# A change to a kernel

A Trainium2 kernel in raw Bass. Each change is traced through the code before it is run; then its result is given, and at the end why.

## The inputs

From the reference program:

~~~python
kernel_name = 'mk_seq_postln_d4_jaxref_r8_6eb67b'
~~~

The reference program's inputs, by name, type and shape:

~~~text
L0_attn_x: float32 [16, 256, 128]
L0_attn_Wq: float32 [128, 128]
L0_attn_bq: float32 [128]
L0_attn_Wk: float32 [128, 128]
L0_attn_bk: float32 [128]
L0_attn_Wv: float32 [128, 128]
L0_attn_bv: float32 [128]
L0_attn_Wo: float32 [128, 128]
L0_attn_bo: float32 [128]
L0_ffn_router_w: float32 [128, 8]
L0_ffn_w1: float32 [8, 128, 512]
L0_ffn_b1: float32 [8, 512]
L0_ffn_w2: float32 [8, 512, 128]
L0_ffn_b2: float32 [8, 128]
L1_attn_W: float32 [384, 128]
L1_attn_b: float32 [384]
L1_ffn_W_r: float32 [128, 128]
L1_ffn_W_k: float32 [128, 128]
L1_ffn_W_v: float32 [128, 128]
L1_ffn_mu_r: float32 [128]
L1_ffn_mu_k: float32 [128]
L2_attn_Wq: float32 [128, 128]
L2_attn_Wk: float32 [128, 128]
L2_attn_Wv: float32 [128, 128]
L2_attn_Wo: float32 [128, 128]
L2_ffn_W_r: float32 [128, 128]
L2_ffn_W_k: float32 [128, 128]
L2_ffn_W_v: float32 [128, 128]
L2_ffn_mu_r: float32 [128]
L2_ffn_mu_k: float32 [128]
L3_attn_W_q: float32 [128, 64]
L3_attn_W_k: float32 [128, 64]
L3_attn_W_v: float32 [128, 64]
L3_attn_W_o: float32 [64, 128]
L3_ffn_gate_w: float32 [16, 128]
L3_ffn_w1: float32 [16, 128, 512]
L3_ffn_w2: float32 [16, 512, 128]
~~~

## The kernel

This version passes the check below. Parts that the changes do not touch are left out, as marked.

~~~python
from contextlib import ExitStack
import numpy as np
import concourse.bass as bass
from concourse import mybir
P = 128
D = 128
SEQS = 16
S = 256
TILES = SEQS * S // P
HEADS = 16
DH = D // HEADS
SLOTS = 4
EPS = 1e-5
E0 = 8
# ... lines 15 to 18 left out
GROUPS0 = 2 * SEQS + E0 - 1
# ... lines 20 to 35 left out
class Seq:
    def __init__(self, n, slot, least, turn):
        self.n, self.slot, self.least, self.turn = n, slot, least, turn
    def back(self, k):
        return self.n - (k if isinstance(self.n, int) else min(k, self.least))
# ... lines 41 to 54 left out
class Norm:
    def __init__(self, sb, sem, name):
        def slots(what, shape):
            return [sb(f"{what}{name}{i}", shape) for i in range(SLOTS)]
        self.res, self.res_sb = slots("res", [P, 2, D]), sem("res_sb" + name)
# ... lines 60 to 66 left out
def wait(eng, sem, n):
    if isinstance(n, int) and n <= 0:
        return
    eng.wait_ge(sem, n)
# ... lines 71 to 73 left out
def post_norm_stack(nc, x, mats, cols, rows, router0, pack0,
                    w_l3, wo_l3, gate, pack3, out):
    with ExitStack() as ctx:
# ... lines 77 to 101 left out
        res, res_sb, ln_x = every.res, every.res_sb, every.ln_x
        zero_col = sb("zero_col", [P, 1])
        xr = [sb(f"xr{i}", [P, 2, 2, RW]) for i in range(SLOTS)]
        xrt = [sb(f"xrt{i}", [P, S]) for i in range(2)]
        EM = max(E0, E3)
        NG = GROUPS0 + 1
        LD = 64
        rw0 = sb("rw0", [P, E0])
# ... lines 110 to 114 left out
        base0 = sb("base0", [P, 2, E0])
# ... lines 116 to 141 left out
        with ExitStack() as mem:
# ... lines 143 to 149 left out
            ob = sb("ob", [P, 4, S], F32, mem)
            rc = [sb(f"rc{i}", [P, 2, HEADS], F32, mem) for i in range(2)]
            on = [sb(f"on{i}", [P, 2, D], F32, mem) for i in range(2)]
            ont = [sb(f"ont{i}", [P, S], F32, mem) for i in range(2)]
# ... lines 154 to 157 left out
        p0 = psum("p0", [P, 512])
        p1 = psum("p1", [P, 512])
        pt = psum("pt", [P, 2, 512])
        pm = psum("pm", [P, 2, 512])
        po = psum("po", [P, 2, 512])
# ... lines 163 to 179 left out
        parts_sb = sem("parts_sb")
# ... lines 181 to 190 left out
        pv_ps = sem("pv_ps")
        o_sb = sem("o_sb")
        ot_ps = sem("ot_ps")
# ... lines 194 to 197 left out
        ont_sb = sem("ont_sb")
        y_ps = sem("y_ps")
        xb_sb = sem("xb_sb")
# ... lines 201 to 205 left out
        xrt_ps, xrt_sb = sem("xrt_ps"), sem("xrt_sb")
        SPLITS = 16 * (2 * len(PAIRS) + 1)
        def mat(name):
            return wm[:, MATS.index(name), :]
# ... lines 210 to 213 left out
        def load_x(sp, q, done, normed):
# ... lines 215 to 223 left out
            wait_apart(sp, xt_ps, done + q.back(3), passed)
            sp.dma_start(xs[q.slot][:, :, 0:D], xg[:, bass.ds(2 * q.n, 2), :]).then_inc(x_loaded[q.slot], 16)
        def transpose_x(pe, q, done):
            pe.wait_ge(x_loaded[q.slot], 16 * (done // SLOTS + q.turn + 1))
            pe.transpose(p0[:, 0:P], xs[q.slot][:, 0, 0:D], ident[:, :])
            pe.transpose(p0[:, P:S], xs[q.slot][:, 1, 0:D], ident[:, :]).then_inc(xt_ps, 1)
        def copy_xt(act, q, done):
            act.wait_ge(xt_ps, done + q.n + 1)
            nc.scalar.copy(xt[q.slot][:, 1:1 + S], p0[:, 0:S]).then_inc(xt_sb, 1)
        def norm_stats(dve, q, done, of=None):
            of = of or every
            dve.wait_ge(of.res_sb, done + q.n + 1)
            for t in range(2):
                nc.vector.bn_stats(of.st[q.slot][:, t, :], of.res[q.slot][:, t, :]).then_inc(of.ln_st, 1)
            for t in range(2):
                wait_apart(dve, of.ln_st, 2 * (done + q.n) + 1 + t, passed)
                nc.vector.bn_aggr(of.mv[q.slot][:, t, :], of.st[q.slot][:, t, :]).then_inc(of.ln_mv, 1)
        def norm_rstd(pool, q, done, of=None):
            of = of or every
            wait_apart(pool, of.ln_mv, 2 * (done + q.n + 1), passed)
            nc.gpsimd.tensor_scalar(of.ve[q.slot][:, :, :], of.mv[q.slot][:, :, 1:2], EPS, None,
                                    ALU.add).then_inc(of.ln_ve, 1)
            pool.wait_ge(of.ln_ve, done + q.n + 1)
            nc.gpsimd.tensor_tensor(of.rstd[q.slot][:, :, :], of.ve[q.slot][:, :, :],
                                    half[:, :].unsqueeze(2), ALU.pow).then_inc(of.ln_rs, 1)
        def norm_apply(dve, q, done, of=None):
            of = of or every
            dve.wait_ge(of.ln_rs, done + q.n + 1)
            for t in range(2):
                nc.vector.tensor_scalar(xg[:, bass.ds(2 * q.n + t, 1), :], of.res[q.slot][:, t:t + 1, :],
                                        of.mv[q.slot][:, t, 0:1], of.rstd[q.slot][:, t, :],
                                        ALU.subtract, ALU.mult).then_inc(of.ln_x, 1)
# ... lines 256 to 261 stand in the diff
                    load_x(sp, q, g, n)
                if (q := at(3)):
                    sp.wait_ge(mt_sb, a + q.n + 1)
                    for of_pair in range(2):
                        r = HALF * of_pair + MAX_AT
                        sp.dma_start(qs[q.slot][r:r + 2 * DH + 1:DH, :, :],
                                     mt[q.slot % 2][3 * HP * of_pair:3 * HP * (of_pair + 1), :]).then_inc(mrows[q.slot], 16)
                if (q := at(1)):
                    if a == 0:
                        sp.wait_ge(consts_v, CONSTS_V)
                    sp.wait_ge(stack_zero, SLOTS * (1 if a == 0 else 2))
                    wait_apart(sp, ts_ps, 16 * (a + q.back(3)), passed)
                    sp.dma_start(qs[q.slot][MAX_AT::DH, :, :].rearrange("r h k -> r (h k)"),
                                 zt[:, 0:S // 2].bitcast(BF16)).then_inc(stacked[q.slot], 16)
                    for part in range(3):
                        wait_apart(sp, parts_sb, 3 * (a + q.n) + part + 1, passed)
                        for r, of in enumerate(PAIRS):
                            for i, stack in enumerate((qs, ks)):
                                if of[i] == part:
                                    sp.dma_start(stack[q.slot][r::DH, :, :].rearrange("r h k -> r (h k)"),
                                                 parts[q.slot % 2][:, part, i, :]).then_inc(stacked[q.slot], 16)
                if routed and (q := at(5)):
                    wait_apart(sp, ln_x, 2 * (n + q.n + 1), passed)
                    wait_apart(sp, scattered[q.slot], 64 * q.turn, passed)
                    for c in range(2):
                        sp.dma_start(xr[q.slot][:, c, :, 0:D], xg[:, bass.ds(2 * q.n, 2), :]
                                     ).then_inc(xr_loaded[q.slot], 16)
            sweep(sp, 6, step, lead=SLOTS if routed else 0)
# ... lines 290 to 294 left out
        def heads_tensor(pe, a, g, causal, layer, routed):
            def half(stack, q, g, at_head):
                return stack[q.slot][HALF * g:HALF * g + HALF, at_head, :]
            def scores(qt, jt, qm, jm, u):
# ... lines 299 to 310 left out
                if causal:
                    at_q, at_k = qtile * P, ktile * P
                    rows_m, rows_t = slice(HALF * gm, HALF * gm + HALF), slice(HALF * gt, HALF * gt + HALF)
# ... lines 314 to 332 left out
                    if qt:
                        keys = half(ks, qt, gt, 2 * bt + e)[:, ktile * P:ktile * P + P]
                        queries = half(qs, qt, gt, 2 * bt + e)
                        k0, k1 = (ktile * P, ktile * P + P) if causal else (0, S)
                        last_t = pe.matmul(theirs[:, e * S + k0:e * S + k1], keys, queries[:, k0:k1],
                                           start=not causal, stop=e == 1 or not causal)
                if causal:
                    for e in range(2):
                        if qm and qtile == 1:
                            keys = half(ks, qm, gm, 2 * bm + e)
                            queries = half(qs, qm, gm, 2 * bm + e)
                            last_m = pe.matmul(mine[:, e * S:e * S + P], queries[:, P:S], keys[:, 0:P],
                                               start=True, stop=True)
                        if qt and ktile == 0:
                            keys = half(ks, qt, gt, 2 * bt + e)
                            queries = half(qs, qt, gt, 2 * bt + e)
                            last_t = pe.matmul(theirs[:, e * S + P:e * S + S], keys[:, 0:P], queries[:, P:S],
                                               start=True, stop=True)
                if qm:
                    last_m.then_inc(ms_ps, 1)
                if qt:
                    last_t.then_inc(ts_ps, 1)
            def times_v(q, j):
                b, kt = j // 2, j % 2
# ... lines 357 to 363 stand in the diff
                    last = pe.matmul(po[32 * i:32 * i + 32, b // 2, c0 + lo:c0 + S],
                                     va[q.slot][:, kt, 4 * b + i, :], ex[j % 2][:, i, lo:S],
                                     start=(kt == 0), stop=(kt == 1))
                last.then_inc(pv_ps, 1)
            def between(at, j, u):
                if (j, u) == (0, 0) and (q := at(0)):
# ... lines 370 to 387 stand in the diff
                if (j, u) in ((2, 1), (3, 1)) and (q := at(0)):
                    pe.wait_ge(parts_sb, 3 * (a + q.n) + j - 1)
                    pe.matmul(p1[:, :], minus_id[:, :], parts[q.slot % 2][:, j - 2, :, :].rearrange("p i k -> p (i k)"),
                              start=False, stop=j == 3, skip_group_check=True).then_inc(split_ps, 1)
                if (j, u) == (1, 1) and (q := at(2)):
                    if at(0):
                        pe.wait_ge(xt_sb, g + at(0).n + 1)
                    elif at(2):
                        pe.wait_ge(v_sb, 2 * (a + at(2).n + 1))
                    wait_apart(pe, m_parts, 4 * (a + q.n + 1), passed)
                    for t in range(2):
                        last = pe.transpose(p0[0:6 * HP, S:2 * S].bitcast(BF16)[:, t * P:t * P + P],
                                            mp[q.slot % 2][:, t, :, :, :].rearrange("p g c h -> p (g c h)"),
                                            ident16[:, :])
                    last.then_inc(mt_ps, 1)
                if (j, u) == (2, 0) and (q := at(1)):
                    if at(2):
                        pe.wait_ge(mt_sb, a + at(2).n + 1)
                    for t in range(2):
                        last = pe.matmul(p0[:, t * P:t * P + P], xt[q.slot][:, 1 + t * P:1 + t * P + P],
                                         mat(f"v{layer}"), start=True, stop=True)
                    last.then_inc(v_ps, 1)
                if routed and (j, u) == (3, 1) and (q := at(5)):
                    if at(1):
                        pe.wait_ge(v_sb, 2 * (a + at(1).n + 1))
                    elif at(2):
                        pe.wait_ge(mt_sb, a + at(2).n + 1)
                    if at(4):
                        pe.wait_ge(ont_sb, a + at(4).n + 1)
                    if at(7):
                        pe.wait_ge(rank_sb, at(7).n + 1)
                    pe.wait_ge(xr_loaded[q.slot], 32 * (q.turn + 1))
# ... lines 420 to 441 stand in the diff
                            pe.wait_ge(rank_sb, at(6).n + 1)
# ... lines 443 to 449 stand in the diff
                            pe.wait_ge(res_sb, n_of(layer) + at(4).n + 1)
                        if at(1):
                            pe.wait_ge(v_sb, 2 * (a + at(1).n + 1))
                        if at(0):
                            pe.wait_ge(parts_sb, 3 * (a + at(0).n + 1))
                    for b in range(4):
                        last = pe.transpose((p0, p1)[u][:, b * P:b * P + P], ob[:, b, u * P:u * P + P], ident[:, :])
                    if u == 1:
                        last.then_inc(ot_ps, 1)
                if (j, u) == (7, 1) and (q := at(3)):
                    pe.wait_ge(o_nrm, 2 * (a + q.n + 1))
                    for t in range(2):
                        last = pe.transpose(p0[:, t * P:t * P + P], on[q.slot % 2][:, t, :], ident[:, :])
                    last.then_inc(ont_ps, 1)
            def step(at):
                for j in range(8):
                    for u in range(2):
                        scores(at(2) if j >= T0 else at(3), (j - T0) % 8, at(1) if j >= M0 else at(2), (j - M0) % 8, u)
                        between(at, j, u)
                    if (q := at(2) if j >= V0 else at(3)):
                        times_v(q, (j - V0) % 8)
            sweep(pe, 8 if routed else 5, step)
        def n_of(layer):
            return 0 if layer == 0 else 3 * SEQS
        def heads_scalar(act, a, g, causal, routed):
            def exps(q, j):
                wait(act, pv_ps, 8 * (a + q.n) + j - 1)
                lo = P if causal and j % 2 else 0
                for u in range(2):
                    act.wait_ge(ts_ps, 16 * (a + q.n) + 2 * j + u + 1)
                    nc.scalar.activation(ex[j % 2][:, :, :].rearrange("p (e g) k -> p g e k", g=2)[:, 1 - u, :, lo:S],
                                         pt[:, u, :].rearrange("p (b k) -> p b k", k=S)[:, :, lo:S],
# ... lines 482 to 491 stand in the diff
                    if j == 0 and (q := at(0)):
                        copy_xt(act, q, g)
                    if j == 1 and (q := at(2)):
                        act.wait_ge(mt_ps, a + q.n + 1)
                        wait(act, ts_ps, 16 * (a + q.back(1)))
                        nc.scalar.copy(mt[q.slot % 2][:, :], p0[0:6 * HP, S:2 * S].bitcast(BF16)[:, 0:S]
                                       ).then_inc(mt_sb, 1)
                    if 1 <= j <= 3 and (q := at(0)):
                        if j == 1:
                            act.wait_ge(qk_ps, a + q.n + 1)
                            if (old := at(2)):
                                act.wait_ge(stacked[old.slot], SPLITS * (a // SLOTS + old.turn + 1))
                        else:
                            act.wait_ge(split_ps, 2 * (a + q.n) + j - 1)
                        to = parts[q.slot % 2][:, j - 1, :, :]
                        if a == 0:
                            nc.scalar.activation(to[:, 0, :], p1[:, 0:S], ACT.Identity, bias=bias[:, 0:1])
                            nc.scalar.activation(to[:, 1, :], p1[:, S:2 * S], ACT.Identity, bias=bias[:, 1:2]
                                                 ).then_inc(parts_sb, 1)
                        else:
                            nc.scalar.copy(to, p1[:, :].rearrange("p (i k) -> p i k", i=2)).then_inc(parts_sb, 1)
                    if j == 7 and (q := at(3)):
                        act.wait_ge(ont_ps, a + q.n + 1)
                        wait(act, y_ps, a + q.back(1))
                        nc.scalar.copy(ont[q.slot % 2][:, :], p0[:, 0:S]).then_inc(ont_sb, 1)
                    if routed and j == 3 and (q := at(5)):
                        act.wait_ge(xrt_ps, q.n + 1)
                        wait(act, lg_ps, q.back(1))
                        nc.scalar.copy(xrt[q.slot % 2][:, :], p0[:, 0:S]).then_inc(xrt_sb, 1)
                    if routed and j == 4 and (q := at(6)):
                        exp_gaps(act, q, 0, E0)
            sweep(act, 7 if routed else 5, step, lead=1 if routed else 0)
        def heads_vector(dve, a, n, causal, layer, routed):
            def row_max(q, j):
                b, qt = j // 2, j % 2
                if j == 0:
                    wait(dve, m_parts, 4 * (a + q.back(1)))
                hi = P if causal and qt == 0 else S
                for u in range(2):
                    dve.wait_ge(ms_ps, 16 * (a + q.n) + 2 * j + u + 1)
                    nc.vector.tensor_reduce(mx[q.slot % 2][:, qt, u, 2 * b:2 * b + 2],
                                            pm[:, u, :].rearrange("p (b k) -> p b k", k=S)[:, :, 0:hi],
                                            AX.X, ALU.max).then_inc(ms_max, 1)
            def split_max(q):
                s = q.slot % 2
                k = 4 * (a + q.n)
                dve.wait_ge(ms_max, 16 * (a + q.n + 1))
                wait(dve, mt_ps, a + q.back(1))
                nc.vector.tensor_scalar(mp[s][:, :, :, 0, :], mx[s][:, :, :, :], -1.0, None,
                                        ALU.mult).then_inc(m_parts, 1)
                dve.wait_ge(m_parts, k + 1)
                nc.vector.scalar_tensor_tensor(mr[s][:, :, :, :], mx[s][:, :, :, :], -1.0, mp[s][:, :, :, 0, :],
                                               ALU.mult, ALU.subtract).then_inc(m_parts, 1)
                dve.wait_ge(m_parts, k + 2)
                nc.vector.tensor_copy(mp[s][:, :, :, 1, :], mr[s][:, :, :, :]).then_inc(m_parts, 1)
                dve.wait_ge(m_parts, k + 3)
                nc.vector.tensor_tensor(mp[s][:, :, :, 2, :], mr[s][:, :, :, :], mp[s][:, :, :, 1, :],
                                        ALU.subtract).then_inc(m_parts, 1)
            def step(at):
# ... lines 551 to 560 stand in the diff
                                                    ALU.add).then_inc(res_sb, 1)
# ... lines 562 to 570 stand in the diff
                        for t in range(2):
                            v = p0[:, t * P:t * P + P].rearrange("p (h d) -> p h d", h=HEADS)
                            dst = va[q.slot][:, t, :, 0:DH]
                            if layer == 0:
                                nc.vector.tensor_tensor(dst, v, row("bv0").rearrange("p (h d) -> p h d", h=HEADS),
                                                        ALU.add).then_inc(v_sb, 1)
                            else:
                                nc.vector.tensor_copy(dst, v).then_inc(v_sb, 1)
                    if j == 6 and (q := at(3)):
                        dve.wait_ge(ot_ps, a + q.n + 1)
                        for t, bank in ((0, p0), (1, p1)):
                            o = bank[:, :].rearrange("p (h d) -> p h d", d=32)
                            r = rc[q.slot % 2][:, t, :]
                            if layer == 2:
                                nc.vector.tensor_scalar(r.unsqueeze(2), o[:, :, DH:DH + 1], 1e-12, None,
                                                        ALU.max).then_inc(o_rc, 1)
                                dve.wait_ge(o_rc, 2 * q.n + t + 1)
                                nc.vector.reciprocal(r, r).then_inc(o_rc2, 1)
                            else:
                                nc.vector.reciprocal(r.unsqueeze(2), o[:, :, DH:DH + 1]).then_inc(o_rc2, 1)
                        for t, bank in ((0, p0), (1, p1)):
                            dve.wait_ge(o_rc2, 2 * (a + q.n) + t + 1)
                            o = bank[:, :].rearrange("p (h d) -> p h d", d=32)
                            nc.vector.tensor_tensor(on[q.slot % 2][:, t, :].rearrange("p (h d) -> p h d", h=HEADS),
# ... lines 595 to 609 stand in the diff
        def heads_pool(pool, a, n, layer, routed):
# ... lines 611 to 618 stand in the diff
                    scatter(pool, q, 0, xr[q.slot][:, 0], xs0)
                if layer == 0 and (q := at(2)):
                    pool.wait_ge(x_first, 16)
                    pool.wait_ge(x_in, 16)
                    pool.wait_ge(rows_sb, SPREAD)
                    wait(pool, res_sb, q.back(3))
                    for t in range(2):
                        ins = nc.gpsimd.tensor_tensor(xb[q.slot][:, t:t + 1, :], xg[:, bass.ds(2 * q.n + t, 1), :],
                                                      row("bo0").unsqueeze(1), ALU.add)
# ... lines 628 to 633 stand in the diff
            kq = [sb(f"kq{i}", [P, 2, S], F32, mem) for i in range(2)]
            v1 = [sb(f"v1_{i}", [P, 2, D], F32, mem) for i in range(2)]
            vn = [sb(f"vn{i}", [P, 2, D], F32, mem) for i in range(2)]
            e1 = [sb(f"e1_{i}", [P, 2, S], F32, mem) for i in range(2)]
            m1 = [sb(f"m1_{i}", [P, 2], F32, mem) for i in range(2)]
            nb1 = [sb(f"nb1_{i}", [P, 2], F32, mem) for i in range(2)]
            sum1 = [sb(f"sum1_{i}", [P, 2], F32, mem) for i in range(2)]
            inv1 = [sb(f"inv1_{i}", [P, 2], F32, mem) for i in range(2)]
        kq_ps, kq_sb, v1_ps, v1_sb = sem("kq_ps"), sem("kq_sb"), sem("v1_ps"), sem("v1_sb")
        s1_ps, s1_nb, e1_sb = sem("s1_ps"), sem("s1_nb"), sem("e1_sb")
        inv1_sb, vn_sb, y1_ps = sem("inv1_sb"), sem("vn_sb"), sem("y1_ps")
        def single_tensor(pe, g, n):
            def step(at):
                if (q := at(0)):
                    wait(pe, xt_sb, g + q.n)
                    transpose_x(pe, q, g)
                at = behind(at, 1)
                if (q := at(3)):
                    s = q.slot % 2
                    pe.wait_ge(vn_sb, 2 * (q.n + 1))
                    wait(pe, res_sb, n + q.back(1))
                    for i in range(2):
                        for t in range(2):
                            last = pe.matmul((po0, po1)[s][:, i * P:i * P + P], e1[s][:, t, i * P:i * P + P],
                                             vn[s][:, t, :], start=(t == 0), stop=(t == 1))
                    last.then_inc(y1_ps, 1)
                if (q := at(1)):
                    s = q.slot % 2
                    pe.wait_ge(kq_sb, 2 * (q.n + 1))
                    wait(pe, e1_sb, 2 * q.back(1))
# ... lines 664 to 667 left out
                if (q := at(0)):
# ... lines 669 to 671 left out
                    pe.matmul(p1[:, 0:S], mat("q1"), xq, start=True, stop=True)
                    pe.matmul(p1[:, S:2 * S], mat("k1"), xq, start=True, stop=True).then_inc(kq_ps, 1)
                    wait(pe, v1_sb, q.n)
                    for t in range(2):
                        last = pe.matmul(pt0[:, t * P:t * P + P], xq[:, t * P:t * P + P], mat("v1"),
# ... lines 677 to 679 left out
        def single_scalar(act, g):
            def step(at):
# ... lines 682 to 684 left out
                if (q := at(1)):
                    s = q.slot % 2
                    act.wait_ge(s1_nb, 2 * q.n + 2)
                    wait(act, y1_ps, q.back(1))
# ... lines 689 to 692 left out
                if (q := at(0)):
                    act.wait_ge(kq_ps, q.n + 1)
                    wait(act, s1_ps, q.back(1))
                    for i, b in enumerate(("bq1", "bk1")):
                        nc.scalar.activation(kq[q.slot % 2][:, i, :], p1[:, i * S:i * S + S], ACT.Identity,
                                             bias=col(b)).then_inc(kq_sb, 1)
            sweep(act, 6, step)
        def single_vector(dve, n):
            def step(at):
# ... lines 702 to 719 left out
                if (q := at(0)):
                    s = q.slot % 2
                    dve.wait_ge(v1_ps, q.n + 1)
                    wait(dve, vn_sb, 2 * (q.back(1)))
# ... lines 724 to 732 left out
        def add_x(dve, q, bank):
            nc.vector.tensor_tensor(res[q.slot][:, :, :], bank[:, 0:S].rearrange("p (t d) -> p t d", t=2),
                                    xg[:, bass.ds(2 * q.n, 2), :], ALU.add).then_inc(res_sb, 1)
# ... lines 736 to 744 left out
        def mixing_tensor(pe, a, g, layer):
            def step(at):
# ... lines 747 to 750 left out
                if (q := at(1)):
# ... lines 752 to 754 left out
                    for t in range(2):
                        last = pe.matmul(p1[:, t * P:t * P + P], mix[s][:, 0, t * P:t * P + P], mat(f"r{layer}"),
# ... lines 757 to 759 left out
                    pe.matmul(pt0[:, 0:S], mat(f"m{layer}"), mix[s][:, 1, :], start=True, stop=True).then_inc(k_ps, 1)
                if (q := at(2)):
                    pe.wait_ge(ka_sb, a + q.n + 1)
                    wait(pe, gv_sb, a + q.n)
                    for t in range(2):
                        last = pe.matmul(pt1[:, t * P:t * P + P], ka[q.slot % 2][:, t * P:t * P + P],
                                         mat(f"w{layer}"), start=True, stop=True)
                    last.then_inc(vf_ps, 1)
            sweep(pe, 5, step)
        def mixing_scalar(act, a, g, layer):
            def step(at):
                if (q := at(0)):
                    copy_xt(act, q, g)
                    act.wait_ge(xt_sb, g + q.n + 1)
                    wait(act, mix_sb, 2 * (a + q.back(1)))
                    for c in range(2):
                        nc.scalar.mul(before[q.slot % 2][:, c, :], xt[q.slot][:, 0:S],
                                      omu[:, 2 * layer - 2 + c:2 * layer - 1 + c]).then_inc(before_sb, 1)
                at = behind(at, 1)
                if (q := at(1)):
                    act.wait_ge(r_ps, a + q.n + 1)
                    nc.scalar.activation(rs[q.slot][:, :, :], p1[:, 0:S].rearrange("p (t d) -> p t d", t=2),
                                         ACT.Sigmoid).then_inc(r_sb, 1)
                    act.wait_ge(k_ps, a + q.n + 1)
                    wait(act, ka_sb, a + q.back(1))
                    nc.scalar.activation(kr[q.slot % 2][:, :], pt0[:, 0:S], ACT.Relu).then_inc(kr_sb, 1)
            sweep(act, 5, step)
        def mixing_vector(dve, a, g, n, layer):
            def step(at):
                at = behind(at, 1)
                if (q := at(0)):
                    s = q.slot % 2
                    wait(dve, k_ps, a + q.back(1))
                    for c, mu in ((0, "mr"), (1, "mk")):
                        dve.wait_ge(before_sb, 2 * (a + q.n) + 1 + c)
                        nc.vector.scalar_tensor_tensor(mix[s][:, c, :], xt[q.slot][:, 1:1 + S],
                                                       col(f"{mu}{layer}"), before[s][:, c, :],
# ... lines 797 to 799 left out
                if (q := at(2)):
# ... lines 801 to 805 left out
                    nc.vector.tensor_tensor(res[q.slot][:, :, :], gv[s][:, :, :], xg[:, bass.ds(2 * q.n, 2), :],
                                            ALU.add).then_inc(res_sb, 1)
                    norm_stats(dve, q, n)
            sweep(dve, 5, step)
        def mixing_pool(pool, a, n):
            def step(at):
                at = behind(at, 1)
                if (q := at(1)):
                    s = q.slot % 2
                    pool.wait_ge(kr_sb, a + q.n + 1)
                    wait(pool, vf_ps, a + q.back(1))
                    nc.gpsimd.tensor_tensor(ka[s][:, :], kr[s][:, :], kr[s][:, :], ALU.mult).then_inc(ka_sb, 1)
                if (q := at(2)):
                    norm_rstd(pool, q, n)
            sweep(pool, 5, step)
        def norm_pool(pool, n, lags, lag):
            def step(at):
                if (q := at(lag)):
                    norm_rstd(pool, q, n)
# ... lines 825 to 844 left out
        def linear_tensor(pe, g, n):
            def step(at):
                if (q := at(0)):
                    wait(pe, xt_sb, g + q.n)
                    wait(pe, vt3_sb, q.back(1))
# ... lines 850 to 873 left out
                if (q := at(2)):
                    pe.wait_ge(o3_sb, q.n + 1)
                    wait(pe, ot3_sb, q.n)
                    wait(pe, res_sb, n + q.n)
                    pe.transpose(po1[:, 0:P], o3[q.slot % 2][:, :, :].rearrange("p t d -> p (t d)"),
                                 ident[:, :]).then_inc(ot3_ps, 1)
                if (q := at(0)):
# ... lines 881 to 883 left out
                    pe.matmul(p1[0:LD, 0:S], wl[:, 0, :], xq, start=True, stop=True)
                    if ahead:
                        pe.wait_ge(xt_sb, g + ahead.n + 1)
                    pe.matmul(p0[0:LD, S:2 * S], wl[:, 2, :], xq, start=True, stop=True).then_inc(t3_ps, 1)
# ... lines 888 to 892 left out
                if (q := at(2)):
                    pe.wait_ge(ot3_sb, q.n + 1)
                    wait(pe, res_sb, n + q.n)
# ... lines 896 to 901 left out
        def linear_scalar(act, g):
            def step(at):
# ... lines 904 to 906 left out
                if (q := at(2)):
                    act.wait_ge(ot3_ps, q.n + 1)
                    wait(act, y3_ps, q.back(1))
                    nc.scalar.copy(ot3[q.slot % 2][:, :], po1[:, 0:P]).then_inc(ot3_sb, 1)
                if (q := at(0)):
                    s = q.slot % 2
                    act.wait_ge(t3_ps, q.n + 1)
                    wait(act, a3_ps, q.back(1))
                    nc.scalar.copy(vt3[s][:, :], p0[0:LD, S:2 * S]).then_inc(vt3_sb, 1)
                    act.wait_ge(low_sb, 2 * q.n + 1)
                    wait(act, tok_sb, q.back(1))
# ... lines 918 to 921 left out
        def linear_vector(dve, n):
            def step(at):
# ... lines 924 to 946 left out
                if (q := at(0)):
                    s = q.slot % 2
                    dve.wait_ge(t3_ps, q.n + 1)
                    wait(dve, el_sb, 2 * (q.back(1)))
                    nc.vector.tensor_scalar(lowt[s][:, :], p1[0:LD, 0:S], 0.0, None, ALU.min).then_inc(low_sb, 1)
# ... lines 952 to 954 left out
                    nc.vector.scalar_tensor_tensor(qt3[s][:, :], p1[0:LD, 0:S], 0.0, elt[s][:, :], ALU.max,
# ... lines 956 to 961 left out
                if (q := at(2)):
# ... lines 963 to 967 left out
                    last.then_inc(res_sb, 1)
# ... lines 969 to 981 left out
        xs0 = nc.dram_tensor("sorted0", (E0 * ROOM0 + 8 * S, RW), F32).ap()
# ... lines 983 to 986 left out
        lg_ps, lg_sb, seen_sb, top_sb, topi_sb, topf_sb = (sem(s) for s in (
            "lg_ps", "lg_sb", "seen_sb", "top_sb", "topi_sb", "topf_sb"))
# ... lines 989 to 994 left out
        def route_tensor(pe, a, g, E, rw):
            def step(at):
# ... lines 997 to 999 left out
                if (q := at(1)):
                    ranks_tensor(pe, q, a, E, pt0)
                if (q := at(0)):
                    pe.wait_ge(xt_sb, g + q.n + 1)
                    wait(pe, lg_sb, a + q.n)
                    for t in range(2):
                        last = pe.matmul(p1[:, t * E:t * E + E], xt[q.slot][:, 1 + t * P:1 + t * P + P], rw[:, :],
                                         start=True, stop=True)
                    last.then_inc(lg_ps, 1)
# ... lines 1009 to 1016 left out
        def choose(dve, q, a, E, choices, part):
            s, k = q.slot % 2, a + q.n
            if part == 0:
                dve.wait_ge(lg_ps, k + 1)
                nc.vector.tensor_copy(lg[s][:, :, 0:E], p1[:, 0:2 * E].rearrange("p (t e) -> p t e", t=2)
                                      ).then_inc(lg_sb, 1)
            elif part == 1:
                wait_apart(dve, lg_sb, k + 1, passed)
                for t in range(2):
                    nc.vector.max(top[s][:, t, :], lg[s][:, t, 0:E]).then_inc(top_sb, 1)
            elif part == 2:
# ... lines 1028 to 1030 left out
            elif part == 3:
                dve.wait_ge(topi_sb, 2 * (k + 1))
                nc.vector.tensor_copy(topf[s][:, :, :], topi[s][:, :, :]).then_inc(topf_sb, 1)
            elif part == 4:
# ... lines 1035 to 1039 left out
            elif part == 5:
# ... lines 1041 to 1050 left out
        def put(dve, q, a, E, choices, base, bank, part):
# ... lines 1052 to 1057 left out
            if part == 0:
# ... lines 1059 to 1062 left out
            elif part == 1:
# ... lines 1064 to 1066 left out
            elif choices == 2:
                e2 = sm[s][:, 0, :]
                if part == 2:
# ... lines 1070 to 1074 left out
                elif part == 3:
# ... lines 1076 to 1081 left out
                elif part == 4:
# ... lines 1083 to 1086 left out
                elif part == 5:
# ... lines 1088 to 1092 left out
                elif part == 6:
# ... lines 1094 to 1096 left out
            else:
                keep, lost, all_e, inv_e = (sm[s][:, i, :] for i in range(4))
                if part == 2:
# ... lines 1100 to 1106 left out
                elif part == 3:
# ... lines 1108 to 1112 left out
                elif part == 4:
# ... lines 1114 to 1117 left out
                elif part == 5:
# ... lines 1119 to 1122 left out
                elif part == 6:
                    dve.wait_ge(wt_sb, w0 + 6)
                    nc.vector.tensor_tensor(pl[s][:, 3, :], lost, keep, ALU.mult).then_inc(wt_sb, 1)
                elif part == 7:
# ... lines 1127 to 1132 left out
        def route_vector(dve, a, E, choices, base):
            count_from_zero()
            def step(at):
                for part in range(8):
                    if (q := at(0)):
                        choose(dve, q, a, E, choices, part)
                    if (q := at(1)):
                        put(dve, q, a, E, choices, base, pt0[:, 0:2 * E], part)
            sweep(dve, 3, step)
        def ranks_tensor(pe, q, a, E, bank):
            pe.wait_ge(sel_sb, a + q.n + 1)
            pe.wait_ge(seen_sb, a // SEQS + a + q.n + 1)
            wait(pe, rank_sb, a + q.n)
            s, before = sel[q.slot], seen[q.slot][:, 0:E]
            pe.matmul(bank[:, 0:E], upto16[:, :], s[:, 0, 0:E], start=True, stop=False)
            pe.matmul(bank[:, 0:E], ones16[:, :], before, start=False, stop=True)
            pe.matmul(bank[:, E:2 * E], upto16[:, :], s[:, 1, 0:E], start=True, stop=False)
            pe.matmul(bank[:, E:2 * E], ones16[:, :], s[:, 0, 0:E], start=False, stop=False)
            pe.matmul(bank[:, E:2 * E], ones16[:, :], before, start=False, stop=True).then_inc(rank_ps, 1)
# ... lines 1152 to 1172 left out
        count_f = sb("count_f", [P, E0])
        count_i = sb("count_i", [P, E0], I32)
        up_i = sb("up_i", [P, E0], I32)
        grp_i = sb("grp_i", [P, E0], I32)
        grp = sb("grp", [P, E0])
        cum = sb("cum", [P, E0])
        past = sb("past", [P, NG, E0])
        spent = sb("spent", [P, NG, E0])
# ... lines 1181 to 1189 left out
        def list_tensor(pe):
            pe.wait_ge(seen_sb, SEQS + 1)
            pe.wait_ge(lg_sb, SEQS)
            pe.matmul(p1[:, 0:E0], ones16[:, :], seen[0][:, 0:E0], start=True, stop=True).then_inc(count_ps, 1)
        def list_vector(dve):
# ... lines 1195 to 1201 left out
            chain(v.tensor_copy(count_i[:, :], p1[:, 0:E0]))
            chain(v.tensor_scalar(count_f[:, :], p1[:, 0:E0], float(S - 1), None, ALU.add))
# ... lines 1204 to 1206 left out
            chain(v.tensor_tensor_scan(cum[:, :], ones[:, 0:E0], grp[:, :], 0.0, ALU.mult, ALU.add))
            chain(v.tensor_tensor(past[:, :, :], cum[:, :].unsqueeze(1).to_broadcast([P, NG, E0]),
                                  iota_g[:, :].unsqueeze(2).to_broadcast([P, NG, E0]), ALU.is_le))
            chain(v.tensor_reduce(g_e[:, :], past[:, :, :], AX.X, ALU.add))
            chain(v.tensor_tensor(spent[:, :, :], past[:, :, :], grp[:, :].unsqueeze(1).to_broadcast([P, NG, E0]),
# ... lines 1212 to 1217 left out
            chain(v.tensor_scalar(g_j[:, :], g_e[:, :], float(E0 - 1), None, ALU.min))
            chain(v.tensor_copy(g_exp[:, :], g_j[:, :]))
            assert done[0] == LIST
        def list_sync(sp):
            sp.wait_ge(list_sb, 1)
            for e in range(E0):
# ... lines 1224 to 1242 left out
        def experts_sync(sp, a, first):
# ... lines 1244 to 1256 left out
            if first:
                sp.wait_ge(tails, 16 * E0)
            sp.wait_ge(zeroed, 16 if first else 32)
            def step(at):
                if (q := at(1)) and (first or not (isinstance(q.n, int) and q.n < SLOTS)):
                    e = sp.value_load(g_exp[0:1, bass.ds(q.n, 1)], min_val=0, max_val=E0 - 1) if first else q.n
                    wait_apart(sp, yt_sb, a + q.back(3), passed)
                    load_weights(q.slot, e)
                if (q := at(0)):
                    if first:
                        r = sp.value_load(g_off[0:1, bass.ds(q.n, 1)], min_val=0, max_val=E0 * ROOM0 + 7 * S)
                    else:
                        r = q.n * CAP3
                    wait_apart(sp, to_row_sb, a + q.back(3), passed)
# ... lines 1271 to 1276 left out
        def experts_tensor(pe, a, T, n):
            hb = [pt0, pt1, pm0, pm1]
            def step(at):
                if (q := at(0)):
                    wait(pe, xet_sb, a + q.n)
                    pe.wait_ge(rows_in_sb[q.slot], 16 * (NG // SLOTS) + 32 * (q.turn + 1) if a else 16 * (q.turn + 1))
                    for i, m in pieces(T):
                        last = pe.transpose(p0[:, i * P:i * P + m], xe[q.slot][0:m, i, 0:D], ident[0:m, 0:m])
                    last.then_inc(xet_ps, 1)
                if (q := at(1)):
                    pe.wait_ge(xet_sb, a + q.n + 1)
                    pe.wait_ge(weights_in[q.slot], 16 * (a // SLOTS + q.turn + 1))
                    for c in range(FC):
                        wait(pe, he_sb, 4 * (a + q.back(1)) + c + 1)
# ... lines 1291 to 1306 left out
        def experts_scalar(act, a, T, n, biased):
            hb = [pt0, pt1, pm0, pm1]
            def step(at):
                if (q := at(1)):
                    wait(act, yt_ps, a + q.back(1))
# ... lines 1312 to 1317 left out
        def experts_vector(dve, a, T, n, biased):
# ... lines 1319 to 1321 left out
            def step(at):
                if (q := at(0)):
                    dve.wait_ge(xet_ps, a + q.n + 1)
                    wait(dve, he_ps, 4 * (a + q.back(1)))
                    nc.vector.tensor_copy(xet[q.slot % 2][:, 0:T], p0[:, 0:T]).then_inc(xet_sb, 1)
                if (q := at(2)):
                    dve.wait_ge(yt_ps, a + q.n + 1)
                    wait(dve, ye_ps, a + q.back(1))
# ... lines 1330 to 1349 left out
        part = [sb(f"part{i}", [P, 2, D]) for i in range(2)]
# ... lines 1351 to 1366 left out
        def combine_sync(sp, a, choices, rows, outs_done, lags, then):
            for s in grp_out:
                sp.wait_ge(s, outs_done)
            def step(at):
                if (q := at(0)):
                    wait_apart(sp, mixed.res_sb, a + q.back(3), passed)
# ... lines 1373 to 1378 left out
        def combine_pool(pool, a, then=None):
            def step(at):
                if then:
                    then(behind(at, 6))
                if (q := at(3)):
                    norm_rstd(pool, q, a, mixed)
            sweep(pool, 12 if then else 5, step)
        def combine_vector(dve, a, choices, got, then=None):
            def step(at):
# ... lines 1388 to 1391 left out
                if (q := at(0)):
                    wait(dve, mixed.res_sb, a + q.back(3))
                    nc.vector.tensor_copy(wrow[q.slot][:, :, 0:choices],
                                          weight[:, bass.ds(2 * q.n, 2), 0:choices]).then_inc(wrow_sb, 1)
                if (q := at(2)):
# ... lines 1397 to 1399 left out
                    if choices == 2:
                        for t in range(2):
                            nc.vector.scalar_tensor_tensor(part[q.slot % 2][:, t:t + 1, :], yr[q.slot][:, t, 0:1, :],
# ... lines 1403 to 1405 left out
                        src = part[q.slot % 2][:, :, :]
# ... lines 1407 to 1411 left out
                    last.then_inc(mixed.res_sb, 1)
# ... lines 1413 to 1431 left out
        def _(sp):
# ... lines 1433 to 1436 left out
            sp.dma_start(rw0[:, :], router0).then_inc(w_in, 16)
# ... lines 1438 to 1444 left out
            sp.dma_start(xs0[E0 * ROOM0:E0 * ROOM0 + 8 * S, :].rearrange("(e p r) d -> p e (r d)", p=P, e=8),
# ... lines 1446 to 1490 left out
        def _(dve):
# ... lines 1492 to 1507 left out
            for name in ("q0", "q2"):
                nc.vector.tensor_scalar(mat(name), mat(name), float(DH) ** -0.5, None, ALU.mult).then_inc(consts_v, 1)
# ... lines 1510 to 1534 left out
        def _(pool):
            g = nc.gpsimd
            for t, v in ((ident, 0.0), (ones, 1.0), (upto, 1.0), (hide_k, 0.0), (hide_q, HIDE), (half, -0.5),
                         (zt, 0.0), (zero_col, 0.0), (half_id, 0.0), (ones16, 1.0), (upto16, 1.0), (ident16, 0.0)):
                g.memset(t[tuple([slice(None)] * len(t.shape))], v).then_inc(cleared, 1)
# ... lines 1540 to 1547 left out
            for rows_of, p_at in ((slice(0, P), HALF), (slice(0, HALF), 0)):
# ... lines 1549 to 1563 left out
            g.iota(base0[:, :, :], [[0, 2], [ROOM0, E0]], base=-1, channel_multiplier=0, **ig).then_inc(consts, 1)
# ... lines 1565 to 1578 left out
            combine_pool(pool, 0, then=lambda at: (q := at(4)) and norm_rstd(pool, q, N))
# ... lines 1580 to 1587 left out
def kernel(**inputs):
# ... lines 1589 to 1610 left out
    laid = {
# ... lines 1612 to 1616 left out
        "pack0": _np.concatenate([a["L0_ffn_w1"], by_chunk(a["L0_ffn_w2"]),
                                  a["L0_ffn_b1"].reshape(E0, FC, P).transpose(0, 2, 1),
                                  a["L0_ffn_b2"].reshape(E0, D, 1)], axis=2),
# ... lines 1620 to 1634 left out
~~~

## The check

Each version is built for the chip and then run in the instruction-level simulator with its race detector on. The run must end, and the outputs must be finite and agree with the reference within bounds. A version can fail by a data race, a semaphore race, a deadlock, NaN or inf, wrong values, a read of memory that it has not written, or a refusal by the build. The simulator fills memory that was never written with NaN and refuses most reads of bytes that still belong to an earlier tile.

## Change 1, to the kernel above

~~~diff
--- before.py
+++ after.py
@@ -256,6 +256,7 @@
         M0 = 1
         T0 = 4
         V0 = T0 + 1
+        assert (V0 + 4) % 8 == 1
         def heads_sync(sp, a, g, n, routed):
             def step(at):
                 if (q := at(0)):
@@ -357,7 +358,9 @@
                 pe.wait_ge(e_sb, 16 * (a + q.n) + 2 * j + 2)
                 pe.wait_ge(v_sb, 2 * (a + q.n + 1))
                 if j == 0:
-                    wait(pe, o_sb, a + q.n)
+                    wait(pe, o_sb, 2 * (a + q.n) - 1)
+                if j == 4:
+                    wait(pe, o_sb, 2 * (a + q.n))
                 lo = kt * P if causal else 0
                 for i in range(4):
                     c0 = (b % 2) * S
@@ -370,18 +373,11 @@
                     wait(pe, v_sb, 2 * (a + q.back(1)))
                     wait(pe, ont_sb, a + q.back(3))
                     transpose_x(pe, q, g)
-                if (j, u) == (0, 1) and (q := at(4)):
-                    pe.wait_ge(ont_sb, a + q.n + 1)
-                    for t in range(2):
-                        last = pe.matmul(p1[:, t * P:t * P + P], ont[q.slot % 2][:, t * P:t * P + P],
-                                         mat(f"o{layer}"), start=True, stop=True)
-                    last.then_inc(y_ps, 1)
                 if j == 1 and (q := at(0)):
                     xq = xt[q.slot][:, 1:1 + S]
                     if u == 0:
                         pe.wait_ge(xt_sb, g + q.n + 1)
                         wait(pe, parts_sb, 3 * (a + q.n))
-                        wait(pe, res_sb, n_of(layer) + q.back(3))
                         by_half(p1[:, 0:S], mat(f"q{layer}"), xq)
                     else:
                         by_half(p1[:, S:2 * S], mat(f"k{layer}"), xq, first=False).then_inc(qk_ps, 1)
@@ -420,22 +416,27 @@
                     for t in range(2):
                         last = pe.transpose(p0[:, t * P:t * P + P], xr[q.slot][:, 0, t, 0:D], ident[:, :])
                     last.then_inc(xrt_ps, 1)
-                if routed and (j, u) == (4, 1):
-                    if (q := at(6)):
-                        if at(5):
-                            pe.wait_ge(xrt_sb, at(5).n + 1)
-                        ranks_tensor(pe, q, 0, E0, p0[:, S:S + 2 * E0])
-                    if (q := at(5)):
-                        pe.wait_ge(xrt_sb, q.n + 1)
-                        wait(pe, lg_sb, q.n)
-                        if at(0):
-                            pe.wait_ge(parts_sb, 3 * (a + at(0).n + 1))
-                        if at(4):
-                            pe.wait_ge(res_sb, n_of(layer) + at(4).n + 1)
-                        for t in range(2):
-                            last = pe.matmul(p1[:, t * E0:t * E0 + E0], xrt[q.slot % 2][:, t * P:t * P + P],
-                                             rw0[:, :], start=True, stop=True)
-                        last.then_inc(lg_ps, 1)
+                if (j, u) == (4, 0) and (q := at(4)):
+                    pe.wait_ge(ont_sb, a + q.n + 1)
+                    if at(0):
+                        pe.wait_ge(parts_sb, 3 * (a + at(0).n + 1))
+                    for t in range(2):
+                        last = pe.matmul(p1[:, S + t * P:S + t * P + P], ont[q.slot % 2][:, t * P:t * P + P],
+                                         mat(f"o{layer}"), start=True, stop=True)
+                    last.then_inc(y_ps, 1)
+                if routed and (j, u) == (4, 1) and (q := at(6)):
+                    if at(5):
+                        pe.wait_ge(xrt_sb, at(5).n + 1)
+                    ranks_tensor(pe, q, 0, E0, p0[:, S:S + 2 * E0])
+                if routed and (j, u) == (5, 0) and (q := at(5)):
+                    pe.wait_ge(xrt_sb, q.n + 1)
+                    wait(pe, lg_sb, q.n)
+                    if at(0):
+                        pe.wait_ge(parts_sb, 3 * (a + at(0).n + 1))
+                    for t in range(2):
+                        last = pe.matmul(p1[:, t * E0:t * E0 + E0], xrt[q.slot % 2][:, t * P:t * P + P],
+                                         rw0[:, :], start=True, stop=True)
+                    last.then_inc(lg_ps, 1)
                 if j == 6 and (q := at(3)):
                     if u == 0:
                         if routed and at(6):
@@ -443,7 +444,7 @@
                         if routed and at(5):
                             pe.wait_ge(xrt_sb, at(5).n + 1)
                             pe.wait_ge(lg_sb, at(5).n + 1)
-                        pe.wait_ge(o_sb, a + q.n + 1)
+                        pe.wait_ge(o_sb, 2 * (a + q.n + 1))
                         if at(2):
                             pe.wait_ge(mt_sb, a + at(2).n + 1)
                         if at(4):
@@ -482,10 +483,12 @@
                                          ACT.Exp).then_inc(e_sb, 1)
             def step(at):
                 for j in range(8):
-                    if j == V0 and (q := at(3)):
-                        act.wait_ge(pv_ps, 8 * (a + q.n + 1))
-                        wait(act, ot_ps, a + q.n)
-                        nc.scalar.copy(ob[:, :, :], po[:, :, :].rearrange("p a (b k) -> p (a b) k", k=S)
+                    if j in (1, V0) and (q := at(3)):
+                        part = slice(0, 2) if j == 1 else slice(2, 4)
+                        act.wait_ge(pv_ps, 8 * (a + q.n) + (4 if j == 1 else 8))
+                        if j == 1:
+                            wait(act, ot_ps, a + q.n)
+                        nc.scalar.copy(ob[:, part, :], po[:, part.start // 2, :].rearrange("p (b k) -> p b k", k=S)
                                        ).then_inc(o_sb, 1)
                     if (q := at(2) if j >= T0 else at(3)):
                         exps(q, (j - T0) % 8)
@@ -551,10 +554,12 @@
                 for j in range(8):
                     if (q := at(1) if j >= M0 else at(2)):
                         row_max(q, (j - M0) % 8)
-                    if j == 0 and (q := at(4)):
+                    if j == M0 - 1 and (q := at(2)):
+                        split_max(q)
+                    if j == 4 and (q := at(4)):
                         dve.wait_ge(y_ps, a + q.n + 1)
                         wait(dve, ln_x, 2 * (n + q.back(3)))
-                        y = p1[:, 0:S].rearrange("p (t d) -> p t d", t=2)
+                        y = p1[:, S:2 * S].rearrange("p (t d) -> p t d", t=2)
                         if layer == 0:
                             dve.wait_ge(xb_sb, q.n + 1)
                             nc.vector.tensor_tensor(res[q.slot][:, :, :], y, xb[q.slot][:, :, :],
@@ -562,9 +567,7 @@
                         else:
                             nc.vector.tensor_tensor(res[q.slot][:, :, :], y,
                                                     xg[:, bass.ds(2 * q.n, 2), :], ALU.add).then_inc(res_sb, 1)
-                    if j == M0 - 1 and (q := at(2)):
-                        split_max(q)
-                    if j == 0 and (q := at(4)):
+                    if j == 4 and (q := at(4)):
                         norm_stats(dve, q, n)
                     if j == 2 and (q := at(1)):
                         dve.wait_ge(v_ps, a + q.n + 1)
@@ -595,15 +598,15 @@
                                                     o[:, :, 0:DH],
                                                     rc[q.slot % 2][:, t, :].unsqueeze(2).to_broadcast([P, HEADS, DH]),
                                                     ALU.mult).then_inc(o_nrm, 1)
-                    if j == 7 and (q := at(4)):
+                    if j == 5 and (q := at(4)):
                         norm_apply(dve, q, n)
                     if routed:
                         if j >= 5 and (q := at(5)):
                             choose(dve, q, 0, E0, 2, j - 5)
                         if j < 3 and (q := at(6)):
                             choose(dve, q, 0, E0, 2, j + 3)
-                        if j >= 3 and (q := at(6)):
-                            put(dve, q, 0, E0, 2, base0, p0[:, S:S + 2 * E0], j - 3)
+                        if j >= 2 and j != 4 and (q := at(6)):
+                            put(dve, q, 0, E0, 2, base0, p0[:, S:S + 2 * E0], j - 2 if j < 4 else j - 3)
                         if j < 2 and (q := at(7)):
                             put(dve, q, 0, E0, 2, base0, p0[:, S:S + 2 * E0], j + 5)
             sweep(dve, 8 if routed else 5, step, lead=SLOTS if routed else 0)
@@ -611,8 +614,6 @@
             for i in range(SLOTS):
                 nc.gpsimd.memset(qs[i][:, :, :].rearrange("p h k -> p (h k)").bitcast(F32), 0.0).then_inc(stack_zero, 1)
             def step(at):
-                if (q := at(4)):
-                    norm_rstd(pool, q, n)
                 if routed and (q := at(7)):
                     wait_apart(pool, place_sb, q.n + 1, passed)
                     number(pool, q, 0, xr[q.slot][:, :, :, D:D + 1])
@@ -628,6 +629,8 @@
                     ins.then_inc(xb_sb, 1)
                 if routed and (q := at(7)):
                     scatter(pool, q, 1, xr[q.slot][:, 1], xs0)
+                if (q := at(4)):
+                    norm_rstd(pool, q, n)
             sweep(pool, 8 if routed else 5, step)
         pt0, pt1, pm0, pm1, po0, po1 = (b[:, i, :] for b in (pt, pm, po) for i in range(2))
         with ExitStack() as mem:
~~~

### Trace

1. Hunks in order.
 - An assert is added: (V0 + 4) % 8 == 1.
 - `times_v`: the `o_sb` wait is split between j == 0 and j == 4 (banks of `po`).
 - `between`: the output projection leaves (0, 1) and `p1[:, 0:S]`. The `res_sb` wait at (1, 0) is dropped.
 - `between`: the projection goes to (4, 0) in `p1[:, S:2S]`. The rank matmuls stay at (4, 1). The logits move to (5, 0) in `p1[:, 0:2*E0]`, without the `res_sb` wait.
 - (6, 0): the `o_sb` count becomes 2 per sequence.
 - ScalarE: the `ob` copy is in two halves, at j 1 and 5.
 - VectorE: `split_max` comes right after `row_max` at j 0. The residual add and stats move to j 4, `norm_apply` to j 5, and `put` parts 0 and 1 to j 2 and 3.
 - Pool: `norm_rstd` goes to the end of the step.

2. Assert: V0 = 5, and 9 % 8 = 1, so it holds. In `times_v` the inner j is (outer − 5) % 8. Inner 0, 1, 2 run at outer 5, 6, 7 of step q+2, and inner 3 to 7 at outer 0 to 4 of step q+3. Index `b // 2` puts inner 0..3 in po bank 0 and 4..7 in bank 1.

3. Do the half copies see complete banks? The copy at outer 1 waits `pv_ps` 8q + 4, so inner 0..3 are done. The copy at outer 5 waits 8q + 8, so all are done. For q = 0 that is 4 and 8. The copies raise `o_sb` to 2q+1 and 2q+2.
 Overwrite: inner 0 of q waits 2q − 1, the first half of q−1. For q = 0 it is −1, which `wait` skips. Inner 4 waits 2q, the second half of q−1. For q = 7 these are 13 and 14. Both banks are guarded.

4. Shapes and `ob`. `po[:, part.start // 2, :]` takes index 0 or 1, 512 wide, viewed as (2, 256), against `ob[:, part, :]` of (2, 256). They match, and ScalarE may read PSUM. The first half waits `ot_ps` at a + q.n, so the transposes of q−1 have read `ob`. The second half follows that wait on the same queue. The reader at (6, 0) waits 2(q+1), which is both halves.

5. Can the copy at outer 1 block in a cycle? It needs `times_v(q, 3)` at the end of PE outer 0, which needs `e_sb` 16q + 8. That is exps inner 3, issued at ScalarE outer 7 of the previous step. PE outer 0 needs nothing from ScalarE j = 1. The copy at j = 5 needs `times_v(q, 7)` at the end of PE outer 4. The new (4, 0) projection needs `parts_sb` 3(at0+1), given at ScalarE j = 3, and `ont_sb` from the previous step's j = 7. The printed lines show no cycle here.

6. Projection at (4, 0): does it meet another user of bank p1? The q/k splits are read last by the third parts copy, and `parts_sb` 3(at0+1) covers that. The `ob` transposes of the step before were read by VectorE at j 6, and (7, 1) waited `o_nrm`. `ont` is rewritten at ScalarE j 7 behind its `y_ps` wait. The write itself is guarded.

7. Dropped wait at (1, 0): `res_sb` at n + q.back(3) protected y of the same step from the q/k matmuls. Now y of at(4) is read in the previous step at j 4. For a middle step (say 8), (6, 0) still waits `res_sb` at(4).n + 1, before the next step's (1, 0), so p1 is clean there.

8. Dropped wait at the logits: who has bank p1 at (5, 0)? Take layer 0, step 5, where at(4) is sequence 1 and at(5) is sequence 0. At (4, 0) PE writes `p1[:, S:2S]` and raises `y_ps` to 2. VectorE at j 4 runs `row_max` inner 3, waits `y_ps` 2, then `ln_x` and `xb_sb`, and reads `p1[:, S:2 * S]` into `res`, raising `res_sb` to 2. At (5, 0) PE writes `p1[:, 0:16]`.
 `p1 = psum("p1", [P, 512])` is fp32, 2 KiB, so both column ranges lie in one bank, on all four quadrants. The Trainium skill's PSUM page says two engines on one bank and quadrant collide even at disjoint columns, reads included, with an error and wrong data, and that guarding goes by bank.

9. Does another wait order them? The logits block waits `xrt_sb` 1 (ScalarE j 3), `lg_sb` 0 (skipped by `wait`) and `parts_sb` 18 (ScalarE). None comes after the residual add.
 The pm reuse waits are in lines left out. Two-bank reuse needs only `row_max` inner 3 of the same u, at the head of VectorE j 4, before the add. `times_v(·, 7)` waits `e_sb`, `v_sb` and no `res_sb`. The rank matmuls wait `sel_sb`, `seen_sb` and `rank_sb`; their producing lines are left out, and `choose` feeds `sel_sb` by j 2. The removed line `pe.wait_ge(res_sb, n_of(layer) + at(4).n + 1)` was the order, and its surviving copy at (6, 0) comes too late. PE may issue the logits while VectorE still reads y. The question stays open as a race.

10. `put` part 0 at j 2: does it need ranks? Its lines are left out. If it waited on `rank_ps`, given at (4, 1), PE would need `row_max` inner 2 from VectorE j 3 to get there. That would be a cycle from step 6 on, when at(6) first exists. The printed lines do not decide it, and step 5 meets the race first.

11. VectorE and Pool order. `norm_rstd` for at(4) waits `ln_mv` from VectorE j 4. `norm_apply` at j 5 waits `ln_rs`. Ahead of it Pool does `number` and scatters for at(7), fed by `put` part 5 at j 0, and the `xb` add for at(2), whose `res_sb` need is older sequences. That ordering advances. `split_max` before the add keeps its `ms_max` wait.

12. Weighing: the split of `po` and `ob` is sound. The fault is the unordered pair on bank p1, PE logits write at (5, 0) against VectorE residual read at j 4, from step 5 of layer 0 on. A possible deadlock through hidden `put` lines ranks second, being unseen and later. The forecast is a race report for a PSUM bank conflict.

Verdict before the run: it fails with a data race (chance of passing: 12 in 100).

### Result

The version failed with a data race.

~~~text
PsumBankConflict: PSUM bank conflict (core 0): DVE READ(p1) and the earlier PE WRITE(p1) both use PSUM bank 1, partitions 0-31, and nothing orders them: the earlier instruction is PE instruction #441 and engine DVE is only synchronized with PE instructions through #430.
Prior Instruction I-3396 :  PE Matmult out=[dt.float32@p1_set+8:[[512, 128], [1, 8]]] in=[dt.float32@rw0_set:[[8, 128], [1, 8]], dt.float32@xrt0_set+128:[[256, 128], [1, 128]]] start_tensor_calc=True stop_tensor_calc=True tile_size=(128, 128) tile_position=(0, 0)  update:S[lg_ps]++1
Current Instruction I-13345 : DVE TensorTensor wait:S[xb_sb]>=2 out=[dt.float32@res1_set:[[256, 128], [1, 256]]] in=[dt.float32@p1_set+256:[[512, 128], [1, 256]], dt.float32@xb1_set:[[256, 128], [1, 256]]] op=AluOpType.add  update:S[res_sb]++1
~~~

## Trying a fix

Steps 8 and 9 of the trace found it: the prior matmul's `p1_set+8` is the second logits tile at (5, 0), PE #441. The current add, with `xb_sb>=2` and `res1`, reads `p1_set+256`; DVE is synchronized only through #430. The logits need the dropped `res_sb` wait.

~~~diff
--- before.py
+++ after.py
@@ -432,4 +432,6 @@
                     pe.wait_ge(xrt_sb, q.n + 1)
                     wait(pe, lg_sb, q.n)
+                    if at(4):
+                        pe.wait_ge(res_sb, n_of(layer) + at(4).n + 1)
                     if at(0):
                         pe.wait_ge(parts_sb, 3 * (a + at(0).n + 1))
~~~

The count comes from the add at VectorE j 4, so the logits follow the read of y. That add needs `y_ps` from (4, 0) and `row_max` inner 3, whose scores PE issues by (4, 1); this adds no cycle. The hidden risk is `put` part 0 at j 2: if it waits for the ranks from (4, 1), a deadlock appears at step 6. Its left-out lines leave that a substantial doubt. Chance of passing: 64 in 100.

The patched version passed the check.

The pass confirms that the `res_sb` wait at `(5, 0)` orders the pair, and that neither it nor `put` part 0 at j 2 deadlocks in the simulator; the patched version was not run on a chip. The doubt about `put` rested on left-out lines. The patch cures the fault. It gives up the deletion of this wait and the overlap of the logits with the read of `y`. No hunk was tested alone.

## Why change 1 failed

The deciding rule, one bank and quadrant at a time for two engines whatever the columns, stands in the Trainium skill's PSUM page. Before the change `y` and the logits also shared a bank, and `pe.wait_ge(res_sb, n_of(layer) + at(4).n + 1)` held the logits. That page measured wrong reads and a collision error on trn2, so a chip would be harmed whenever the accesses overlap.

The trace in hindsight. The verdict was right. Step 8 named the pair, bank and sequences, and step 9 decided it by listing the remaining waits: `xrt_sb` 1, `lg_sb` 0, `parts_sb` 3 × 6 = 18. One detail of step 8 is loose: it has VectorE wait `ln_x`, but where `q.n` is the plain number 1 the count is 2 × (0 + 1 − 3) = −4, which `wait` skips.

The pm reuse waits in step 9 and the `put` lines in step 10 rested on left-out code. The race report confirms that no unseen wait ordered the pair. The doubt in step 10, a cycle through `put` part 0 at j 2, is settled for the simulator: the patched version keeps that placement and ends. It likewise keeps the split `po` and `ob` copies and the dropped `(1, 0)` wait, which agrees with steps 3 to 7.

To carry over. When a schedule change moves a PSUM access or drops a wait, list the waits that still order it against every access by another engine to the same bank and 32-partition quadrant, reads included, even where their columns are disjoint.
